# A change to a kernel

A Trainium2 kernel in raw Bass. Each change is traced through the code before it is run; then its result is given, and at the end why.

## The inputs

From the reference program:

~~~python
kernel_name = 'mk_sandwich_d4_jaxref_r8_c25b3a'
~~~

The reference program's inputs, by name, type and shape:

~~~text
L0_attn_x: float32 [1, 2048, 128]
L0_attn_ln1_w: float32 [128]
L0_attn_ln1_b: float32 [128]
L0_attn_ln2_w: float32 [128]
L0_attn_ln2_b: float32 [128]
L0_attn_time_decay: float32 [128]
L0_attn_time_first: float32 [128]
L0_attn_tmk: float32 [128]
L0_attn_tmv: float32 [128]
L0_attn_tmr: float32 [128]
L0_attn_att_kw: float32 [128, 128]
L0_attn_att_vw: float32 [128, 128]
L0_attn_att_rw: float32 [128, 128]
L0_attn_att_ow: float32 [128, 128]
L0_attn_f_tmk: float32 [128]
L0_attn_f_tmr: float32 [128]
L0_attn_f_kw: float32 [512, 128]
L0_attn_f_rw: float32 [128, 128]
L0_attn_f_vw: float32 [128, 512]
L0_ffn_Win: float32 [128, 64]
L0_ffn_bin_: float32 [64]
L0_ffn_W1: float32 [64, 16]
L0_ffn_b1: float32 [64, 16]
L0_ffn_W2: float32 [64, 16]
L0_ffn_b2: float32 [64]
L0_ffn_Wout: float32 [64, 128]
L0_ffn_bout: float32 [128]
L1_attn_wq: float32 [128, 128]
L1_attn_wk: float32 [128, 128]
L1_attn_wv: float32 [128, 128]
L1_attn_wo: float32 [128, 128]
L1_attn_wg1: float32 [128, 8]
L1_attn_wg2: float32 [8, 128]
L1_attn_norm_w: float32 [128]
L1_ffn_k0: bool [256, 512]
L1_ffn_k1: bool [512, 512]
L1_ffn_k2: bool [512, 128]
L1_ffn_s0: float32 []
L1_ffn_s1: float32 []
L1_ffn_s2: float32 []
L2_attn_in_proj_weight: float32 [3072, 128]
L2_attn_in_proj_bias: float32 [3072]
L2_attn_out_proj_weight: float32 [128, 1024]
L2_attn_out_proj_bias: float32 [128]
L2_ffn_router_w: float32 [64, 128]
L2_ffn_e_bias: float32 [64]
L2_ffn_Wg: float32 [64, 128, 64]
L2_ffn_Wu: float32 [64, 128, 64]
L2_ffn_Wd: float32 [64, 64, 128]
L2_ffn_SWg: float32 [128, 128]
L2_ffn_SWu: float32 [128, 128]
L2_ffn_SWd: float32 [128, 128]
L3_attn_in_proj_w: float32 [512, 128]
L3_attn_conv_w: float32 [256, 1, 4]
L3_attn_conv_b: float32 [256]
L3_attn_x_proj_w: float32 [32, 256]
L3_attn_dt_proj_w: float32 [256, 256]
L3_attn_dt_proj_b: float32 [256]
L3_attn_A_log: float32 [256, 16]
L3_attn_D_param: float32 [256]
L3_attn_out_proj_w: float32 [128, 256]
L3_ffn_gate_w: float32 [16, 128]
L3_ffn_gate_bias: float32 [16]
L3_ffn_w1: float32 [16, 64, 128]
L3_ffn_w2: float32 [16, 128, 64]
L3_ffn_w3: float32 [16, 64, 128]
L3_ffn_ws1: float32 [64, 128]
L3_ffn_ws2: float32 [128, 64]
L3_ffn_ws3: float32 [64, 128]
~~~

## The kernel

This version passes the check below. Parts that the changes do not touch are left out, as marked.

~~~python
from contextlib import ExitStack, contextmanager
import concourse.bass as bass
import numpy as np
from concourse import mybir
P = 128
T = 2048
N = 512
CHUNKS = T // N
TILES = N // P
PAD = 4
LEAD = 3
F32 = mybir.dt.float32
# ... lines 13 to 19 left out
NORMS = ["pre0", "ln1", "ln2", "post0", "pre1", "post1", "pre2", "rms", "post2", "pre3", "post3",
         "pre4", "post4", "pre5", "post5", "pre6", "post6", "pre7", "post7"]
NORM = {name: i for i, name in enumerate(NORMS)}
# ... lines 23 to 28 left out
LAYOUT = [
    [("kw", 128), ("vw", 128), ("rw", 128), ("ow", 128), ("frw", 128), ("fkw", 512), ("fvw", 512),
     ("vec", 12)],
# ... lines 32 to 52 left out
def cols(c, off=0, n=N):
    return bass.ds(c * N + off, n) if not isinstance(c, int) else slice(c * N + off, c * N + off + n)
class Chain:
# ... lines 56 to 60 left out
    def wait(self, but=0):
        self.eng.wait_ge(self.sem, self.reg + (self.n - but))
    @contextmanager
    def each(self, count, per):
        start, reg = self.n, self.reg
        with self.eng.Fori(0, count) as i:
            self.reg = reg + i * per
            yield i
        assert self.n - start == per, (self.n - start, per)
        self.reg = reg
        self.n = start + count * per
def y_before(layer):
    return CHUNKS * (1 + sum(k not in CENTRED for k in range(layer)))
def hold(eng, sem, value):
    if not isinstance(value, int) or value > 0:
        eng.wait_ge(sem, value)
        if not isinstance(value, int):
            eng.nop(nofuse=True)
def at_least(eng, sem, value):
    if not isinstance(value, int) or value > 0:
        eng.wait_ge(sem, value)
def sandwich(nc, x, out, weights, bools, moe0, moe1, consts, selectors, rope):
    ctx = ExitStack()
    with ctx:
        def sb(name, shape, dt=F32):
            return ctx.enter_context(nc.sbuf_tensor(name, shape, dt))
# ... lines 87 to 93 stand in the diff
            q_bank2 k_bank2 g1_bank g2_bank k2_ready sigq_ready q_used g1_ready gate_ready
            m_ready md_ready me_ready s_ready rs_ready vb_bank vb_used st_ready
            qm_ready qm_used og_ready nrm_ready wo_bank setup2
            f_setup a1_bank a1_relu a2_bank a2_relu a3_bank
            comb_bank comb_ready
            lg_bank lg_ready sc_bank coef_ready ct_bank ct_ready
            g_bank u_bank sg_ready t_ready hid_ready e_done
            coef_stored coef_loaded0 coef_loaded1
            a_ready xs_bank xs_ready conv_ready xa_ready z_bank z_ready dt_bank dt_ready dl_ready du_ready bc_bank bc_read bcp_ready
            bb_bank cb_bank bs_ready da_ready db_ready hs_done hc_ready sum_done carry_saved
            x_hi_ready x_split gu_hi_ready gu_split d_hi_ready d_split hh_ready hl_ready
            sc_copied qr_ready fx_split a1_split a2_split
            yt_ready yg_ready mo_bank mo_ready sum_ready back_ready""".split()
        s = {n: ctx.enter_context(nc.semaphore(n)) for n in names}
        resid = sb("resid", [P, T])
        mean0 = sb("mean0", [P, T])
        normed = sb("normed", [P, T])
        y = sb("y", [P, T])
        sq = sb("sq", [P, T])
        rstd = sb("rstd", [P, T])
        tmp = sb("tmp", [P, T])
        with nc.sbuf_tensor("g", [P, 13, T + PAD], F32) as g:
            pass
        parts = sb("parts", [P, 13, T + PAD], F32R)
        arena = [sb(f"arena{i}", [P, ARENA[i]]) for i in range(2)]
        kbool_words = arena[1][:, 3100:3100 + 896].bitcast(mybir.dt.uint32)
# ... lines 120 to 122 left out
        neg_ident = sb("neg_ident", [P, P])
        coef_dram = nc.dram_tensor("coef_scratch", (80, T), F32).ap()
        small = sb("small", [P, 64])
        carry = sb("carry", [P, 32])
        ps = ctx.enter_context(nc.psum_tensor("ps", [P, 8, N], F32))
        ident, centring, averaging = (const[:, i * 128:(i + 1) * 128] for i in range(3))
        sel_bc = sel
        def W(layer, name, a=0, b=None):
            lo, hi = AT[layer][name]
            return arena[layer % 2][:, lo + a:(hi if b is None else lo + b)]
        def derived(layer, a, b):
            return arena[layer % 2][:, WIDTH[layer] + a:WIDTH[layer] + b]
        def G(i, c, off=0, n=N):
            return g[:, i, cols(c, off, n)]
        def turned(a, n_experts):
            per_bank = N // n_experts
            at = (a % per_bank) * n_experts
            return ps[:, 4 + a // per_bank, at:at + n_experts]
        def nam_hidden(j):
            return g[:, j // 4, (j % 4) * N:(j % 4 + 1) * N]
        def nam_parts(j):
            return [parts[:, k + j // 4, (j % 4) * N:(j % 4 + 1) * N] for k in (2, 4)]
        def nam_lo_of(j):
            return "nam_lo_dve" if j % 2 == 0 else "nam_lo_pool"
        def two_of(a, b, k):
            return g[:, a if k % 4 < 2 else b, 2 * (k % 2) * N:2 * (k % 2 + 1) * N].rearrange("p (r n) -> p r n", r=2)
        def H(c):
            return normed[:, cols(c)]
        def fast_states(e):
            home = (1, 3, 10, 5)[e // 2]
            return g[:, home, (e % 2) * 2 * N:(e % 2 + 1) * 2 * N].rearrange("p (r n) -> p r n", r=2)
        def fast_decay(c):
            return ps[:, 1 + c, :]
        def v_bank(k):
# ... lines 157 to 162 stand in the diff
        nam_b1, nam_bout = small[:, 0:8], small[:, 8:9]
        scales = small[:, 9:12]
        comb_bias, comb_sum = small[:, 12:13], small[:, 52:53]
        one = small[:, 13:14]
        eps5, eps6 = small[:, 49:50], small[:, 50:51]
        sign0, sign1, sign2 = parts[:, 6, 0:512], parts[:, 7, 0:2048], parts[:, 6, 512:1024]
        hid1 = [parts[:, k, 0:T] for k in (2, 3)]
        hid2 = [parts[:, k, 0:T] for k in (4, 5)]
        comb, comb_t = derived(4, 0, 128), derived(4, 128, 256)
        wo_normed = derived(2, 0, 128)
        wout_centred = derived(6, 0, 256)
        neg_a = small[:, 16:48]
        diag_d = g[:, 12, 1536:1792].rearrange("p (i n) -> p i n", i=2)
        sc_rows = g[:, 0, 0:T]
        coef_rows = g[0:64, 4, 0:T]
        coef_wide = [g[:, 2 + k, 0:T] for k in range(2)]
        bc_rows = g[0:96, 12, 0:1536].bitcast(BF16)
        pair_w = [g[:, 7, i * PAIR:(i + 1) * PAIR] for i in range(2)]
        x_hi, x_lo, hid_hi, hid_lo = (parts[:, k, 0:T] for k in (8, 9, 10, 11))
        w_hi = [parts[:, 12, 2 * i * PAIR:(2 * i + 1) * PAIR] for i in range(2)]
        w_lo = [parts[:, 12, (2 * i + 1) * PAIR:2 * (i + 1) * PAIR] for i in range(2)]
        x_tiles = x.rearrange("(c a p) f -> p c a f", a=TILES, p=P)
        out_tiles = out.rearrange("(c a p) f -> p c a f", a=TILES, p=P)
        x_in = g[:, 11:13, 0:1024]
        carried = carry.rearrange("p (i n) -> p i n", i=2)
        def states(k):
# ... lines 189 to 194 left out
        def _(sp):
# ... lines 196 to 201 left out
            for layer in range(LAYERS):
                if layer >= 2:
                    sp.wait_ge(s["centred"], CHUNKS * (layer + 1))
                sp.dma_start(arena[layer % 2][:, 0:WIDTH[layer]],
                             weights[:, lo:lo + WIDTH[layer]]).then_inc(s["w_loaded"], 16)
                sp.wait_ge(s["w_loaded"], 16 * (layer + 1))
# ... lines 208 to 250 left out
        def _(pe):
            def mm(o, lhsT, rhs, start=True, stop=True, **kw):
                return nc.tensor.matmul(o, lhsT, rhs, start=start, stop=stop, **kw)
# ... lines 254 to 258 left out
                by = "sq_act" if name in ACT_SQUARES else "sq_pool"
                k = (ACT_SQUARES if name in ACT_SQUARES else POOL_SQUARES).index(name)
                for c in range(CHUNKS):
                    pe.wait_ge(s[by], k * CHUNKS + c + 1)
                    mm(ps[:, bank + c, :], matrix, sq[:, cols(c)]).then_inc(s["var_ready"], 1)
            def boundary(layer):
                if layer not in CENTRED:
                    centre(y_before(layer), lambda c: y[:, cols(c)], 0)
                if layer == 3:
                    pe.wait_ge(s["comb_ready"], 2)
                variance(f"post{layer}")
                if layer + 1 < LAYERS:
                    variance(f"pre{layer + 1}")
            def h(layer, c):
                pe.wait_ge(s["h_ready"], layer * CHUNKS + c + 1)
            def three_passes(o, w, x, start=True, stop=True):
                mm(o, w[0], x[0], start, False, skip_group_check=True)
                mm(o, w[0], x[1], False, False, skip_group_check=True)
                return mm(o, w[1], x[0], False, stop, skip_group_check=True)
            pe.wait_ge(s["consts_loaded"], 16)
            for c in range(CHUNKS):
                pe.wait_ge(s["x_loaded"], 16 * CHUNKS)
                for a in range(TILES):
                    last = nc.tensor.transpose(ps[:, c, a * P:(a + 1) * P],
                                               x_in[:, c // 2, (c % 2) * 512 + a * P:(c % 2) * 512 + (a + 1) * P],
                                               ident)
# ... lines 285 to 290 stand in the diff
                return mm(o, last_w[w], G(0, c, 0), False, True)
# ... lines 292 to 311 stand in the diff
            for c in range(CHUNKS):
                pe.wait_ge(s["rw_ready"], c + 1)
                mm(ps[:, c, :], W(0, "ow"), G(4, c)).then_inc(s["ow_bank"], 1)
            for c in range(CHUNKS):
                pe.wait_ge(s["x1_ready"], c + 1)
                mm(ps[:, 4 + c, :], centring, G(5, c)).then_inc(s["centred"], 1)
            variance("ln2", 0)
            for c in range(CHUNKS):
                pe.wait_ge(s["mix_ready"], c + 1)
                mm(ps[:, c, :], W(0, "frw"), G(4, c)).then_inc(s["fr_bank"], 1)
            pe.wait_ge(s["sr2_ready"], CHUNKS)
            for c in range(CHUNKS):
                pe.wait_ge(s["relu_ready"], 4 * c)
                for m in range(4):
                    mm(ps[:, m, :], W(0, "fkw", m * 128, m * 128 + 128), G(2, c)).then_inc(s["fk_bank"], 1)
                for m in range(4):
                    pe.wait_ge(s["kk_ready"], 4 * c + m + 1)
                    last = mm(ps[:, 4 + c, :], W(0, "fvw", m * 128, m * 128 + 128),
                              g[:, 7, m * N:(m + 1) * N], m == 0, m == 3)
                last.then_inc(s["fv_bank"], 1)
            boundary(0)
            pe.wait_ge(s["w_loaded"], 32)
            pe.wait_ge(s["nam_setup"], 1)
            h(1, 3)
            mm(ps[:, 7, 0:1], W(1, "wout")[0:64], W(1, "b2")[0:64]).then_inc(s["nam_bias_bank"], 1)
# ... lines 337 to 346 left out
            pe.wait_ge(s["w_loaded"], 48)
# ... lines 348 to 360 left out
            def spread_v(k):
# ... lines 362 to 364 left out
                mm(ps[:, v_bank(k), :], W(2, "wv", e * 128, e * 128 + 128), H(c)).then_inc(s["vb_bank"], 1)
# ... lines 366 to 385 left out
            pe.wait_ge(s["x_ready"], 4 * CHUNKS)
# ... lines 387 to 399 left out
            for c in range(CHUNKS):
# ... lines 401 to 412 left out
                else:
                    pe.wait_ge(s["w_loaded"], 80)
# ... lines 415 to 436 left out
            def experts(layer, n_experts, pairs, order, r0):
                pe.wait_ge(s["w_loaded"], 16 * (layer + 1))
# ... lines 439 to 442 left out
                pe.wait_ge(s["x_ready"], CHUNKS * (layer + 1))
                for c in range(CHUNKS):
                    pe.wait_ge(s["lg_ready"], CHUNKS * order + c + 1)
                    for a in range(c * TILES, (c + 1) * TILES):
                        last = nc.tensor.transpose(turned(a, n_experts), sc_rows[0:n_experts, a * P:(a + 1) * P],
                                                   ident[0:n_experts, 0:n_experts])
# ... lines 449 to 480 left out
                for c in range(CHUNKS):
                    for a in range(TILES):
                        at = (c * TILES + a) * n_experts
                        last = nc.tensor.transpose(ps[0:n_experts, 4 + c, a * P:(a + 1) * P],
                                                   y[:, at:at + n_experts], ident)
# ... lines 486 to 496 left out
            pe.wait_ge(s["w_loaded"], 7 * 16)
# ... lines 498 to 532 left out
            def sum_n(nb, step, stop=False):
                pe.wait_ge(s["hc_ready"], step + 1)
                for i in range(2):
                    last = mm(ps[:, i, :], ident, tmp[:, (2 * nb + i) * N:(2 * nb + i + 1) * N], False, stop,
# ... lines 537 to 541 left out
            pe.sem_inc(s["sum_done"], 2)
# ... lines 543 to 577 left out
            for c in range(CHUNKS):
                pe.wait_ge(s["sum_ready"], c + 1)
                for a in range(TILES):
                    last = nc.tensor.transpose(ps[:, 4 + c, a * P:(a + 1) * P],
                                               g[:, 9, c * N + a * P:c * N + (a + 1) * P], ident)
                last.then_inc(s["raw_ready"], 1)
        @block.scalar
        def _(act):
            chain = Chain(act, s["act_chain"])
            def f(o, i, func, **kw):
                return nc.scalar.activation(o, i, func, **kw)
            def use_log_exp():
                act.preload_act_table_set("natural_log_exp_and_others")
            def square(name, src, sem, base, **bias):
                k = ACT_SQUARES.index(name)
                for c in range(CHUNKS):
                    act.wait_ge(s[sem], base + c + 1)
                    f(sq[:, cols(c)], src(c), ACT.Square, **bias).then_inc(s["sq_act"], 1)
            def rstd_of(name, eps, bank=4):
                k = NORM[name]
                for c in range(CHUNKS):
                    act.wait_ge(s["var_ready"], k * CHUNKS + c + 1)
                    chain(f(rstd[:, cols(c)], ps[:, bank + c, :], ACT.Ln, bias=eps))
                    chain.wait()
                    f(rstd[:, cols(c)], rstd[:, cols(c)], ACT.Exp, scale=-0.5).then_inc(s["rstd_ready"], 1)
            def boundary(layer):
                square(f"post{layer}", lambda c: ps[:, c, :], "centred", CHUNKS * (layer + 2),
                       **(dict(bias=comb_bias) if layer == 4 else {}))
                rstd_of(f"post{layer}", eps5)
                if layer + 1 < LAYERS:
                    rstd_of(f"pre{layer + 1}", eps5)
            use_log_exp()
            act.wait_ge(s["zeroed"], 1)
# ... lines 611 to 624 stand in the diff
                last.then_inc(s[used], 1)
                act.wait_ge(s[used], c + 1)
                pair = g[:, slot:slot + 2, cols(c)]
                f(pair, pair, ACT.Exp, scale=-1.0).then_inc(s[done], 1)
            for c in range(CHUNKS):
                act.wait_ge(s["kd_bank"], c + 1)
                clipped_exps(c, 11, small[:, 15:16], small[:, 14:15], "eb_clipped", "eb_ready")
                clipped_exps(c, 1, W(0, "vec", 7, 8), neg_bonus, "kd_used", "ee_ready")
            for c in range(CHUNKS):
                act.wait_ge(s["r_bank"], c + 1)
                f(G(7, c), ps[:, c, :], ACT.Sigmoid, bias=r_bias).then_inc(s["sr_ready"], 1)
            use_log_exp()
            for c in range(CHUNKS):
                act.wait_ge(s["den_ready"], c + 1)
                chain(f(y[:, cols(c)], y[:, cols(c)], ACT.Ln))
                chain.wait()
                f(y[:, cols(c)], y[:, cols(c)], ACT.Exp, scale=-1.0).then_inc(s["rd_ready"], 1)
            square("ln2", lambda c: ps[:, 4 + c, :], "centred", CHUNKS)
            rstd_of("ln2", eps5, 0)
            for c in range(CHUNKS):
                act.wait_ge(s["fr_bank"], c + 1)
                f(G(8, c), ps[:, c, :], ACT.Sigmoid).then_inc(s["sr2_ready"], 1)
            use_log_exp()
            for c in range(CHUNKS):
                act.wait_ge(s["kk_ready"], 4 * c)
                for m in range(4):
# ... lines 651 to 659 left out
            for c in range(CHUNKS):
                act.wait_ge(s["nam_s_bank"], c + 1)
                for j in range(8):
                    if c:
                        act.wait_ge(s[nam_lo_of(j)], 4 * (c - 1) + j // 2 + 1)
                    f(nam_hidden(j), ps[:, c, :], ACT.Relu,
                      scale=W(1, "w1", j, j + 1), bias=nam_b1[:, j:j + 1]).then_inc(s["nam_relu"], 1)
# ... lines 667 to 670 left out
            for c in range(CHUNKS):
                act.wait_ge(s["k_bank2"], c + 1)
                f(G(0, c), ps[:, c, :], ACT.Copy).then_inc(s["k2_ready"], 1)
                act.wait_ge(s["q_bank2"], c + 1)
                f(G(5, c), ps[:, 4 + c, :], ACT.Sigmoid).then_inc(s["sigq_ready"], 1)
            for c in range(CHUNKS):
                act.wait_ge(s["g1_bank"], c + 1)
                f(tmp[0:8, cols(c)], ps[0:8, c, :], ACT.Copy).then_inc(s["g1_ready"], 1)
# ... lines 679 to 682 left out
            for c in range(CHUNKS):
                act.wait_ge(s["md_ready"], c + 1)
                f(G(3, c), G(3, c), ACT.Exp)
                f(G(4, c), G(4, c), ACT.Exp).then_inc(s["me_ready"], 1)
            for c in range(CHUNKS):
                act.wait_ge(s["s_ready"], c + 1)
                chain(f(rstd[:, cols(c)], G(2, c, 1), ACT.Ln))
                chain.wait()
                f(rstd[:, cols(c)], rstd[:, cols(c)], ACT.Exp, scale=-1.0).then_inc(s["rs_ready"], 1)
# ... lines 692 to 695 left out
            def first(c):
                act.wait_ge(s["a1_split"], 4 * c)
                for m in range(4):
                    act.wait_ge(s["a1_bank"], 4 * c + m + 1)
                    f(g[:, 0, m * N:(m + 1) * N], ps[:, m, :], ACT.Relu, scale=scales[:, 0:1])\
                        .then_inc(s["a1_relu"], 1)
            first(0)
            for c in range(CHUNKS):
                act.wait_ge(s["a2_split"], 4 * c)
                for m in range(4):
                    act.wait_ge(s["a2_bank"], 4 * c + m + 1)
                    f(g[:, 1, m * N:(m + 1) * N], ps[:, 4 + m, :], ACT.Relu, scale=scales[:, 1:2])\
# ... lines 708 to 710 left out
                else:
                    act.wait_ge(s["comb_bank"], 1)
                    f(comb_t, ps[:, 0, 0:128], ACT.Copy)
                    f(comb_sum, ps[:, 1, 0:1], ACT.Identity, bias=W(4, "bo")).then_inc(s["comb_ready"], 1)
                act.wait_ge(s["a3_bank"], c + 1)
                f(y[:, cols(c)], ps[:, 7, :], ACT.Copy, scale=scales[:, 2:3]).then_inc(s["y_ready"], 1)
            act.wait_ge(s["comb_bank"], 2)
            f(comb, ps[:, 6, 0:128], ACT.Copy)
            f(comb_bias, ps[:, 5, 0:1], ACT.Copy).then_inc(s["comb_ready"], 1)
            boundary(3)
            boundary(4)
            def experts(layer, n_experts, pairs, order, r0):
                base1, base0 = (0, 0) if layer == 5 else (17, 16)
                for c in range(CHUNKS):
                    act.wait_ge(s["h_ready"], CHUNKS * layer + c + 1)
                    f(x_hi[:, cols(c)], H(c), ACT.Copy).then_inc(s["x_hi_ready"], 1)
                    act.wait_ge(s["lg_bank"], CHUNKS * order + c + 1)
                    f(sc_rows[0:n_experts, cols(c)], ps[0:n_experts, c, :], ACT.Sigmoid).then_inc(s["lg_ready"], 1)
                def gate_up_hi(r, slot, loaded):
                    act.wait_ge(s[f"pair_loaded{slot}"], loaded)
                    at_least(act, s["u_bank"], 4 * r - 4)
                    f(w_hi[slot][:, 0:256], pair_w[slot][:, 0:256], ACT.Copy).then_inc(s["gu_hi_ready"], 1)
                def down_hi(r, slot):
                    at_least(act, s["e_done"], 4 * r - 4)
                    f(w_hi[slot][:, 256:384], pair_w[slot][:, 256:384], ACT.Copy).then_inc(s["d_hi_ready"], 1)
# ... lines 736 to 740 left out
                def hidden_hi(n, c):
                    act.wait_ge(s["hid_ready"], n + 1)
                    at_least(act, s["e_done"], n - 3)
                    f(hid_hi[:, cols(c)], g[:, 6, (c % 2) * N:(c % 2 + 1) * N], ACT.Copy).then_inc(s["hh_ready"], 1)
# ... lines 745 to 757 left out
                f(g[:, 1, 0:w], ps[:, 4:6, :].rearrange("p b n -> p (b n)")[:, 0:w], ACT.Copy)\
                    .then_inc(s["sc_copied"], 1)
                round_of(r0, 1, 16 * (base0 + 1))
                for c in range(CHUNKS):
                    act.wait_ge(s["ct_bank"], CHUNKS * order + c + 1)
                    f(coef_rows[0:n_experts, cols(c)], ps[0:n_experts, 4 + c, :], ACT.Copy)\
# ... lines 764 to 771 left out
                for c in range(CHUNKS):
                    act.wait_ge(s["e_done"], CHUNKS * (r0 + pairs) + c + 1)
                    f(y[:, cols(c)], ps[:, c, :], ACT.Copy).then_inc(s["y_ready"], 1)
            experts(5, 64, 32, 0, 0)
            boundary(5)
            act.wait_ge(s["w_loaded"], 7 * 16)
            act.wait_ge(s["a_ready"], 1)
            f(neg_a, W(6, "a_log"), ACT.Exp).then_inc(s["a_ready"], 1)
            for c in range(CHUNKS):
                for i in range(2):
                    act.wait_ge(s["xs_bank"], 2 * c + i + 1)
                    f(g[:, 8 + i, cols(c, LEAD)], ps[:, 4 * i + c, :], ACT.Copy).then_inc(s["xs_ready"], 1)
# ... lines 784 to 791 left out
            for c in range(CHUNKS):
                for i in (1, 0):
# ... lines 794 to 796 left out
                    chain.wait()
                    chain(f(G(8 + i, c), G(8 + i, c), ACT.Exp, scale=-1.0))
                    chain.wait()
                    f(G(8 + i, c), G(8 + i, c), ACT.Ln, bias=one).then_inc(s["dt_ready"], 1)
            act.wait_ge(s["mo_bank"], 1)
            f(wout_centred, ps[:, 0, 0:256], ACT.Copy).then_inc(s["mo_ready"], 1)
            act.wait_ge(s["dl_ready"], CHUNKS)
            act.wait_ge(s["a_ready"], 3)
            def state_step(c, k, n, saved=None):
# ... lines 806 to 809 left out
                f(g[:, 8, k * N:(k + 1) * N], ps[:, B_BANK, :], ACT.Copy).then_inc(s["bs_ready"], 1)
                hold(act, s["hs_done"], step + 1)
                for i in range(2):
                    f(decays(nb, i), G(4 + i, c), ACT.Exp,
                      scale=neg_a[:, bass.ds(n + 16 * i, 1)]).then_inc(s["da_ready"], 1)
                if saved is not None:
                    f(carried[:, :, bass.ds(saved, 1)], states((k + 2) % 4)[:, :, N - 1:N], ACT.Copy)\
# ... lines 817 to 823 left out
            def sums_out(c):
                hold(act, s["sum_done"], 16 * c + 18)
                for i in range(2):
                    f(G(i, c), ps[:, i, :], ACT.Copy).then_inc(s["yt_ready"], 1)
            act.sem_inc(s["yt_ready"], 1)
            for n in (0, 1):
                state_step(0, n, n)
            with act.Fori(0, CHUNKS - 1) as c:
                states_2_to_15(c)
                for n in (0, 1):
                    state_step(c + 1, n, n, 14 + n)
                sums_out(c)
            states_2_to_15(CHUNKS - 1)
            sums_out(CHUNKS - 1)
            boundary(6)
            experts(7, 16, 8, 1, 33)
            boundary(7)
            for c in range(CHUNKS):
                act.wait_ge(s["raw_ready"], CHUNKS + c + 1)
                f(G(10, c), ps[:, 4 + c, :], ACT.Copy).then_inc(s["back_ready"], 1)
        @block.gpsimd
        def _(pool):
            pv = nc.gpsimd
            def square(name, src, sem, base):
                for c in range(CHUNKS):
                    pool.wait_ge(s[sem], base + c + 1)
                    pv.tensor_tensor(sq[:, cols(c)], src(c), src(c), ALU.mult).then_inc(s["sq_pool"], 1)
            def R(c):
                return resid[:, cols(c)]
            square("pre0", R, "x_ready", 0)
            square("ln1", H, "h_ready", 0)
            def token_shift(base):
# ... lines 856 to 861 stand in the diff
                    pool.wait_ge(s["x_hi_ready"], CHUNKS * order + c + 1)
                    pv.tensor_tensor(x_lo[:, cols(c)], H(c), x_hi[:, cols(c)].bitcast(F32), ALU.subtract)\
                        .then_inc(s["x_split"], 1)
                def weights_lo(r, slot, a, b, ready, done):
                    pool.wait_ge(s[ready], r + 1)
                    pv.tensor_tensor(w_lo[slot][:, a:b], pair_w[slot][:, a:b], w_hi[slot][:, a:b].bitcast(F32),
                                     ALU.subtract).then_inc(s[done], 1)
                def gate_up_lo(r, slot):
                    weights_lo(r, slot, 0, 256, "gu_hi_ready", "gu_split")
                def down_lo(r, slot):
                    weights_lo(r, slot, 256, 384, "d_hi_ready", "d_split")
                def round_of(r, slot, following=True):
                    for c in range(CHUNKS):
                        if following and c == 1:
                            gate_up_lo(r + 1, 1 - slot)
                        pool.wait_ge(s["hh_ready"], 4 * r + (c + 1))
                        pv.tensor_tensor(hid_lo[:, cols(c)], g[:, 6, (c % 2) * N:(c % 2 + 1) * N],
                                         hid_hi[:, cols(c)].bitcast(F32), ALU.subtract).then_inc(s["hl_ready"], 1)
                    if following:
                        down_lo(r + 1, 1 - slot)
                gate_up_lo(r0, 1)
                down_lo(r0, 1)
                round_of(r0, 1)
                round_of(r0 + 1, 0)
                with pool.Fori(0, pairs // 2 - 1) as i:
# ... lines 887 to 889 left out
            for layer in range(1, LAYERS):
                square(f"pre{layer}", R, "x_ready", CHUNKS * layer)
                if layer == 1:
                    for c in range(CHUNKS):
                        for j in range(1, 8, 2):
                            hi, lo = nam_parts(j)
                            pool.wait_ge(s["nam_hi"], 4 * c + j // 2 + 1)
                            pv.tensor_tensor(lo, nam_hidden(j), hi.bitcast(F32), ALU.subtract)\
# ... lines 898 to 902 left out
                if layer == 2:
                    for c in range(CHUNKS):
                        pool.wait_ge(s["m_ready"], c + 1)
                        pv.tensor_tensor(G(3, c), G(1, c, 0), G(1, c, 1), ALU.subtract)
                        pv.tensor_tensor(G(4, c), G(0, c), G(1, c, 1), ALU.subtract).then_inc(s["md_ready"], 1)
                    pool.wait_ge(s["rope_loaded"], 16)
                    for c in range(CHUNKS):
                        pool.wait_ge(s["q_used"], c + 1)
                        pv.tensor_tensor(G(8, c), G(5, c), G(10, c), ALU.mult)
                        pv.tensor_tensor(G(9, c), G(5, c), G(11, c), ALU.mult).then_inc(s["qr_ready"], 1)
                    pool.wait_ge(s["qr_ready"], CHUNKS)
                    for c in range(CHUNKS):
                        for e in range(8):
# ... lines 916 to 919 left out
                            pv.tensor_tensor(
                                g[:, 2, 2 * par * N:(2 * par + 2) * N].rearrange("p (r n) -> p r n", r=2),
                                fast_states(e), g[:, 8:10, cols(c)], ALU.mult).then_inc(s["qm_ready"], 1)
                if layer == 6:
                    pool.wait_ge(s["du_ready"], CHUNKS)
                    pool.sem_inc(s["db_ready"], 4)
                    with pool.Fori(0, CHUNKS) as c:
                        with pool.Fori(0, 4) as m:
                            for k in range(4):
# ... lines 929 to 932 left out
                                pv.tensor_tensor(
                                    g[:, 10, 2 * nb * N:(2 * nb + 2) * N].rearrange("p (i n) -> p i n", i=2),
                                    g[:, 6:8, cols(c)],
                                    g[:, 8:9, k * N:(k + 1) * N].to_broadcast([P, 2, N]),
                                    ALU.mult).then_inc(s["db_ready"], 1)
        @block.vector
        def _(dve):
            v = nc.vector
            chain = Chain(dve, s["dve_chain"])
            def tt(o, a, b, op=ALU.mult):
                return v.tensor_tensor(o, a, b, op)
            def scale_by_rstd(name, o, src, done):
                for c in range(CHUNKS):
                    dve.wait_ge(s["rstd_ready"], NORM[name] * CHUNKS + c + 1)
                    tt(o(c), src(c), rstd[:, cols(c)]).then_inc(s[done], 1)
            def R(c):
                return resid[:, cols(c)]
            def boundary(layer):
                for c in range(CHUNKS):
                    dve.wait_ge(s["rstd_ready"], NORM[f"post{layer}"] * CHUNKS + c + 1)
                    if layer == 4:
                        chain(v.scalar_tensor_tensor(tmp[:, cols(c)], ps[:, c, :], comb_bias, rstd[:, cols(c)],
                                                     ALU.add, ALU.mult))
                    else:
                        chain(tt(tmp[:, cols(c)], ps[:, c, :], rstd[:, cols(c)]))
                    chain.wait()
                    tt(R(c), R(c), tmp[:, cols(c)], ALU.add).then_inc(s["x_ready"], 1)
                if layer + 1 < LAYERS:
                    scale_by_rstd(f"pre{layer + 1}", H, R, "h_ready")
            for k, value in ((13, 1.0), (49, 1e-5), (50, 1e-6)):
                v.memset(small[:, k:k + 1], value)
            v.memset(g[:, 0, 0:1], 0.0)
            v.memset(g[:, 8, 0:1], -1e38)
# ... lines 966 to 1005 stand in the diff
                chain(v.scalar_tensor_tensor(G(3, c), ps[:, 4 + c, :], v_bias, G(12, c), ALU.add, ALU.mult))
                chain(v.tensor_tensor_scan(G(10, c, 1), G(11, c), G(12, c), g[:, 10, cols(c, 0, 1)],
                                           ALU.mult, ALU.add))
# ... lines 1009 to 1014 stand in the diff
                tt(y[:, cols(c)], y[:, cols(c)], G(2, c), ALU.add).then_inc(s["den_ready"], 1)
                chain(tt(G(4, c), G(1, c), G(9, c, 0)))
# ... lines 1017 to 1032 stand in the diff
                chain(tt(tmp[:, cols(c)], ps[:, 4 + c, :], rstd[:, cols(c)]))
                chain.wait()
                v.tensor_scalar(G(0, c, 1), tmp[:, cols(c)], ln2_w, ln2_b, ALU.mult, ALU.add)\
                    .then_inc(s["h1_ready"], 1)
            for c in range(CHUNKS):
                dve.wait_ge(s["d_ready"], c + 1)
                mix(G(2, c), f_tmk, c)
                mix(G(4, c), f_tmr, c).then_inc(s["mix_ready"], 1)
            for c in range(CHUNKS):
                dve.wait_ge(s["fv_bank"], c)
                for m in range(4):
                    dve.wait_ge(s["relu_ready"], 4 * c + m + 1)
                    tt(g[:, 7, m * N:(m + 1) * N], g[:, 6, m * N:(m + 1) * N], g[:, 6, m * N:(m + 1) * N])\
                        .then_inc(s["kk_ready"], 1)
            for c in range(CHUNKS):
                dve.wait_ge(s["sr2_ready"], c + 1)
                dve.wait_ge(s["fv_bank"], c + 1)
                chain(tt(tmp[:, cols(c)], G(8, c), ps[:, 4 + c, :]))
                chain.wait()
                tt(y[:, cols(c)], G(5, c), tmp[:, cols(c)], ALU.add).then_inc(s["y_ready"], 1)
            dve.wait_ge(s["w_loaded"], 32)
            v.scalar_tensor_tensor(nam_b1, W(1, "w1"), W(1, "bin"), W(1, "b1"), ALU.mult, ALU.add)
            for j in range(8):
                last = v.tensor_scalar(nam_wout[j], W(1, "wout"), W(1, "w2", j, j + 1), None, ALU.mult)
            chain(last)
            chain.wait()
            chain(v.tensor_copy(nam_w[0], derived(1, 0, 1024)))
            chain.wait()
            tt(nam_w[1], derived(1, 0, 1024), nam_w[0].bitcast(F32), ALU.subtract).then_inc(s["nam_setup"], 1)
            boundary(0)
            for c in range(CHUNKS):
                for j in range(8):
# ... lines 1065 to 1072 left out
                    chain.wait()
                    hi, lo = nam_parts(j - 1)
                    tt(lo, nam_hidden(j - 1), hi.bitcast(F32), ALU.subtract).then_inc(s["nam_lo_dve"], 1)
            boundary(1)
            dve.wait_ge(s["w_loaded"], 48)
            v.memset(g[:, 1, 0:1], 0.0)
            chain(v.memset(g[:, 2, 0:1], 1.0))
            chain.wait()
# ... lines 1081 to 1088 left out
            for c in range(CHUNKS):
                dve.wait_ge(s["me_ready"], c + 1)
                v.tensor_tensor_scan(G(2, c, 1), G(3, c), G(4, c), g[:, 2, cols(c, 0, 1)],
                                     ALU.mult, ALU.add).then_inc(s["s_ready"], 1)
                dve.wait_ge(s["s_ready"], c + 1)
            dve.wait_ge(s["wo_bank"], 1)
            v.tensor_scalar(wo_normed, ps[:, 7, 0:128], W(2, "norm_w"), None, ALU.mult).then_inc(s["setup2"], 1)
            dve.wait_ge(s["rope_loaded"], 16)
            for c in range(CHUNKS):
                dve.wait_ge(s["rs_ready"], c + 1)
                chain(tt(G(4, c), G(4, c), rstd[:, cols(c)]))
                chain.wait()
                chain(v.tensor_scalar(fast_decay(c), G(4, c), -1.0, 1.0, ALU.mult, ALU.add))
                tt(G(6, c), G(4, c), G(10, c))
                chain(tt(G(7, c), G(4, c), G(11, c)))
            chain.wait()
            dve.wait_ge(s["qr_ready"], CHUNKS)
            def inputs(k):
                dve.wait_ge(s["vb_bank"], k + 1)
                tt(two_of(0, 11, k), g[:, 6:8, cols(k // 8)],
                   ps[:, v_bank(k):v_bank(k) + 1, :].to_broadcast([P, 2, N])).then_inc(s["vb_used"], 1)
            inputs(0)
            for k in range(8 * CHUNKS):
# ... lines 1112 to 1118 left out
                for r in range(2):
                    state = fast_states(e)[:, r, :]
                    last = v.tensor_tensor_scan(state, fast_decay(c), two_of(0, 11, k)[:, r, :],
                                                state[:, N - 1:N] if c else 0.0, ALU.mult, ALU.add)
# ... lines 1123 to 1127 left out
            dve.wait_ge(s["w_loaded"], 64)
            dve.wait_ge(s["bools_loaded"], 16)
            tt(sign0, kbool[:, 0:512], kbool[:, 512:1024], ALU.subtract)
            v.tensor_scalar(sign1, kbool[:, 1024:3072], 2.0, -1.0, ALU.mult, ALU.add)
            v.tensor_scalar(sign2, kbool[:, 3072:3584], 2.0, -1.0, ALU.mult, ALU.add)
            v.tensor_scalar(scales[:, 0:1], W(3, "s", 0, 1), 4.0, None, ALU.mult)
            v.tensor_scalar(scales[:, 1:2], W(3, "s", 1, 2), 2.0, None, ALU.mult)
            v.tensor_copy(scales[:, 2:3], W(3, "s", 2, 3)).then_inc(s["f_setup"], 1)
            boundary(2)
            def split(o, src):
                chain(v.tensor_copy(o[0], src))
                chain.wait()
                return tt(o[1], src, o[0].bitcast(F32), ALU.subtract)
# ... lines 1141 to 1159 left out
            def experts(layer, E, pairs, groups, keep_groups, top, order, r0):
# ... lines 1161 to 1185 left out
                def step(ins):
                    chain(ins)
                    chain.wait()
# ... lines 1189 to 1204 left out
                dve.wait_ge(s["w_loaded"], 16 * (layer + 1))
                dve.wait_ge(s["sc_bank"], order + 1)
                dve.wait_ge(s["sc_copied"], order + 1)
                step(tt(by(biased, E), by(score, E), bias.unsqueeze(1).to_broadcast([P, tiles, E]), ALU.add))
                step(v.tensor_reduce(best, by(biased, size), AX_X, ALU.max))
                if layer == 5:
                    step(tt(by(equal, size), by(biased, size), over(best, size), ALU.is_equal))
                    step(v.tensor_reduce(count, by(equal, size), AX_X, ALU.add))
                    step(v.scalar_tensor_tensor(others, equal, -BIG, biased, ALU.mult, ALU.add))
# ... lines 1214 to 1216 left out
                    step(v.tensor_scalar(two, two, -1.0, BIG, ALU.add, ALU.mult))
                    step(tt(group, group, two, ALU.add))
                    step(tt(second, second, group, ALU.max))
                    step(tt(group, best, second, ALU.add))
# ... lines 1221 to 1230 left out
                step(tt(better, better, ahead, ALU.add))
                glu(4 * r0 + 2, 2)
                glu(4 * r0 + 3, 3)
                step(v.tensor_reduce(keep, by(better, groups), AX_X, ALU.add))
# ... lines 1235 to 1245 left out
                else:
                    step(v.tensor_scalar(keep, keep, -1.0, BIG, ALU.add, ALU.mult))
                    step(tt(by(kept, size), by(kept, size), over(keep, size), ALU.add))
# ... lines 1249 to 1258 left out
                weighted = v.scalar_tensor_tensor(coef, replaced, BIG, score, ALU.is_equal, ALU.mult)
# ... lines 1260 to 1263 left out
                if layer == 5:
                    step(v.tensor_reduce(total, by(coef, E), AX_X, ALU.add))
                    step(v.tensor_scalar(total, total, 1e-20, None, ALU.add))
                    step(v.reciprocal(share, total))
                    step(v.tensor_scalar(share, share, 2.5, None, ALU.mult))
# ... lines 1269 to 1277 left out
            dve.wait_ge(s["w_loaded"], 7 * 16)
            v.tensor_scalar(W(6, "a_log"), W(6, "a_log"), 80.0, None, ALU.min).then_inc(s["a_ready"], 1)
            dve.wait_ge(s["a_ready"], 2)
            v.tensor_scalar(neg_a, neg_a, -1.0, None, ALU.mult).then_inc(s["a_ready"], 1)
            for i in range(2):
                v.tensor_scalar(diag_d[:, i, :], ident, W(6, "d", i, i + 1), None, ALU.mult)
            chain(v.memset(g[:, 8:10, 0:LEAD], 0.0))
            chain.wait()
            for c in range(CHUNKS):
                dve.wait_ge(s["xs_ready"], 2 * c + 2)
                for j in range(4):
                    for i in range(2):
                        window, tap = g[:, 8 + i, cols(c, j)], W(6, "conv", 4 * i + j, 4 * i + j + 1)
                        if j == 0:
                            chain(v.tensor_scalar(G(4 + i, c), window, tap, None, ALU.mult))
                            continue
                        chain.wait(but=0 if (j, i) == (3, 1) else 1)
                        last = v.scalar_tensor_tensor(G(4 + i, c), window, tap, G(4 + i, c), ALU.mult, ALU.add)
# ... lines 1296 to 1302 left out
            def b_and_c(c):
# ... lines 1304 to 1306 left out
                chain.wait()
                v.tensor_tensor(rest, ps[0:96, c, :], high, ALU.subtract).then_inc(s["bc_read"], 1)
                dve.wait_ge(s["bc_read"], c + 1)
                chain(v.tensor_copy(mid, rest))
                chain.wait()
                chain(v.tensor_copy(high[32:64], mid[32:64]))
                v.tensor_tensor(high[64:96], rest[64:96], mid[64:96], ALU.subtract).then_inc(s["bcp_ready"], 1)
            b_and_c(0)
            for c in range(CHUNKS):
# ... lines 1316 to 1318 left out
                tt(g[:, 4:6, cols(c)], g[:, 8:10, cols(c)], g[:, 10:12, cols(c)], ALU.add)\
# ... lines 1320 to 1322 left out
            chain.wait()
            dve.wait_ge(s["bcp_ready"], CHUNKS)
            dve.sem_inc(s["hs_done"], 2)
            dve.sem_inc(s["carry_saved"], 4)
            def scan(k, n, step):
# ... lines 1328 to 1330 left out
                for i in range(2):
                    at = slice((2 * (k % 2) + i) * N, (2 * (k % 2) + i + 1) * N)
                    ins = v.tensor_tensor_scan(states(k)[:, i, :], decays(k % 2, i), g[:, 10, at],
                                               carry[:, bass.ds(n + 16 * i, 1)], ALU.mult, ALU.add)
# ... lines 1335 to 1359 left out
            for c in range(CHUNKS):
                dve.wait_ge(s["x_ready"], LAYERS * CHUNKS + c + 1)
                tt(G(9, c), R(c), mean0[:, cols(c)], ALU.add).then_inc(s["sum_ready"], 1)
def kernel(**inputs):
# ... lines 1364 to 1393 left out
    packed = [
        dict(kw=L(0, "att_kw").T, vw=L(0, "att_vw").T, rw=L(0, "att_rw").T, ow=L(0, "att_ow").T,
             frw=L(0, "f_rw").T, fkw=L(0, "f_kw").T, fvw=tiled(L(0, "f_vw").T),
             vec=_np.stack([L(0, n) for n in ("ln1_w", "ln1_b", "ln2_w", "ln2_b", "tmk", "tmv", "tmr",
                                              "time_first", "f_tmk", "f_tmr", "time_decay")]
# ... lines 1399 to 1426 left out
        E, Hn, I = gate.shape
# ... lines 1428 to 1464 left out
~~~

## The check

Each version is built for the chip and then run in the instruction-level simulator with its race detector on. The run must end, and the outputs must be finite and agree with the reference within bounds. A version can fail by a data race, a semaphore race, a deadlock, NaN or inf, wrong values, a read of memory that it has not written, or a refusal by the build. The simulator fills memory that was never written with NaN and refuses most reads of bytes that still belong to an earlier tile.

## Change 1, to the kernel above

~~~diff
--- before.py
+++ after.py
@@ -87,7 +87,7 @@
         names = """w_loaded bools_loaded sel_loaded consts_loaded x_loaded rope_loaded pair_loaded0 pair_loaded1
             out_stored y_ready x_ready h_ready centred sq_act sq_pool var_ready rstd_ready
             dve_chain act_chain zeroed raw_ready
-            h1_ready d_ready mix_ready k_bank v_bank r_bank sr_ready pp_ready mixed_ready bias_bank bias_ready
+            h1_ready d_ready mix_ready k_bank v_bank r_bank sr_ready pp_ready rest_ready decay_negated mixed_ready bias_bank bias_ready srd_ready
             kd_bank kd_used eb_clipped eb_ready ee_ready den_ready rd_ready rw_ready decay_ready ow_bank x1_ready
             fr_bank fk_bank relu_ready kk_ready fv_bank sr2_ready
             nam_s_bank nam_relu nam_used nam_hi nam_lo_dve nam_lo_pool nam_setup nam_bias_bank nam_bias
@@ -157,6 +157,7 @@
             return 5 + k % 3
         now_w = {w: derived(0, 256 * i, 256 * i + 128) for i, w in enumerate(("kw", "vw", "rw"))}
         last_w = {w: derived(0, 256 * i + 128, 256 * i + 256) for i, w in enumerate(("kw", "vw", "rw"))}
+        rest_of = {w: small[:, 56 + i:57 + i] for i, w in enumerate(("kw", "vw", "rw"))}
         v_bias, r_bias, neg_bonus = small[:, 53:54], small[:, 54:55], small[:, 55:56]
         nam_wout = [derived(1, j * 128, (j + 1) * 128) for j in range(8)]
         nam_w = [parts[:, 12, k * 1024:(k + 1) * 1024] for k in range(2)]
@@ -285,6 +286,10 @@
                 last.then_inc(s["raw_ready"], 1)
             centre(0, lambda c: y[:, cols(c)], 4)
             variance("pre0", 0)
+            pe.wait_ge(s["w_loaded"], 16)
+            pe.wait_ge(s["x_ready"], CHUNKS)
+            mm(ps[:, 7, 0:1], W(0, "vw"), W(0, "vec", 1, 2))
+            mm(ps[:, 7, 1:2], W(0, "rw"), W(0, "vec", 1, 2)).then_inc(s["bias_bank"], 1)
             variance("ln1", 0)
             def shifted(o, w, c):
                 mm(o, now_w[w], G(0, c, 1), True, False)
@@ -292,20 +297,19 @@
             def less_last_max(c):
                 pe.wait_ge(s["pp_ready"], c + 1)
                 mm(ps[:, c, :], neg_ident[:, :], G(8, c, 0), False, True, skip_group_check=True).then_inc(s["kd_bank"], 1)
-            pe.wait_ge(s["w_loaded"], 16)
-            pe.wait_ge(s["x_ready"], CHUNKS)
-            mm(ps[:, 7, 0:1], W(0, "vw"), W(0, "vec", 1, 2))
-            mm(ps[:, 7, 1:2], W(0, "rw"), W(0, "vec", 1, 2)).then_inc(s["bias_bank"], 1)
+            def k_of(c):
+                pe.wait_ge(s["h1_ready"], c + 1)
+                shifted(ps[:, c, :], "kw", c).then_inc(s["k_bank"], 1)
+            pe.wait_ge(s["rest_ready"], 1)
             pe.wait_ge(s["mixed_ready"], 1)
-            pe.wait_ge(s["bias_ready"], 1)
-            for c in range(CHUNKS):
-                pe.wait_ge(s["h1_ready"], c + 1)
-                pe.wait_ge(s["rstd_ready"], CHUNKS * (NORM["ln1"] + 1))
-                shifted(ps[:, c, :], "kw", c).then_inc(s["k_bank"], 1)
-                if c:
-                    less_last_max(c - 1)
+            k_of(0)
+            for c in range(CHUNKS):
+                if c + 1 < CHUNKS:
+                    k_of(c + 1)
+                less_last_max(c)
+                if c == CHUNKS - 1:
+                    pe.wait_ge(s["bias_ready"], 1)
                 shifted(ps[:, 4 + c, :], "vw", c).then_inc(s["v_bank"], 1)
-            less_last_max(CHUNKS - 1)
             for c in range(CHUNKS):
                 pe.wait_ge(s["kd_used"], c + 1)
                 shifted(ps[:, c, :], "rw", c).then_inc(s["r_bank"], 1)
@@ -611,14 +615,19 @@
             for c in range(CHUNKS):
                 act.wait_ge(s["raw_ready"], c + 1)
                 f(y[:, cols(c)], ps[:, c, :], ACT.Copy).then_inc(s["y_ready"], 1)
+            act.wait_ge(s["w_loaded"], 16)
+            f(small[:, 15:16], W(0, "vec", 10, 11), ACT.Exp).then_inc(s["decay_ready"], 1)
+            act.wait_ge(s["rest_ready"], 1)
+            for w, k in (("kw", 4), ("vw", 5), ("rw", 6)):
+                f(now_w[w], W(0, w), ACT.Copy, scale=W(0, "vec", k, k + 1))
+                last = f(last_w[w], W(0, w), ACT.Copy, scale=rest_of[w])
+            last.then_inc(s["mixed_ready"], 1)
             rstd_of("pre0", eps5, 0)
             rstd_of("ln1", eps5, 0)
-            act.wait_ge(s["w_loaded"], 16)
-            f(small[:, 15:16], W(0, "vec", 10, 11), ACT.Exp).then_inc(s["decay_ready"], 1)
             act.wait_ge(s["bias_bank"], 1)
             f(v_bias, ps[:, 7, 0:1], ACT.Copy)
             f(r_bias, ps[:, 7, 1:2], ACT.Copy).then_inc(s["bias_ready"], 1)
-            act.wait_ge(s["mixed_ready"], 1)
+            act.wait_ge(s["decay_negated"], 1)
             def clipped_exps(c, slot, over, under, used, done):
                 f(G(slot, c), ps[:, c, :], ACT.Relu, bias=over)
                 last = f(G(slot + 1, c), ps[:, c, :], ACT.Relu, scale=-1.0, bias=under)
@@ -856,6 +865,10 @@
                 for c in range(CHUNKS):
                     pool.wait_ge(s["h1_ready"], base + c + 1)
                     pv.tensor_tensor(G(1, c), G(0, c, 1), G(0, c, 0), ALU.subtract).then_inc(s["d_ready"], 1)
+            for c in range(CHUNKS):
+                pool.wait_ge(s["sr_ready"], c + 1)
+                pool.wait_ge(s["rd_ready"], c + 1)
+                pv.tensor_tensor(G(7, c), G(7, c), y[:, cols(c)], ALU.mult).then_inc(s["srd_ready"], 1)
             token_shift(CHUNKS)
             def experts(layer, pairs, order, r0):
                 for c in range(CHUNKS):
@@ -966,40 +979,40 @@
             v.memset(g[:, 9:11, 0:1], 0.0)
             chain(v.memset(carry[:, :], 0.0))
             v.memset(small[:, 51:52], 0.0).then_inc(s["zeroed"], 1)
+            vec = [W(0, "vec", k, k + 1) for k in range(12)]
+            ln1_w, ln1_b, ln2_w, ln2_b, tmk, tmv, tmr, bonus, f_tmk, f_tmr = vec[:10]
+            w_decay = small[:, 14:15]
             dve.wait_ge(s["consts_loaded"], 16)
+            v.tensor_scalar(neg_ident[:, :], ident, -1.0, None, ALU.mult)
+            dve.wait_ge(s["w_loaded"], 16)
+            for w, amount in (("kw", tmk), ("vw", tmv), ("rw", tmr)):
+                v.tensor_scalar(rest_of[w], amount, -1.0, 1.0, ALU.mult, ALU.add)
+            v.tensor_scalar(neg_bonus, bonus, -1.0, None, ALU.mult)
+            chain(v.tensor_scalar(g[:, 0, 0:1], ln1_b, -1.0, None, ALU.mult))
+            chain.wait()
+            dve.sem_inc(s["rest_ready"], 1)
             for c in range(CHUNKS):
                 dve.wait_ge(s["centred"], c + 1)
                 tt(mean0[:, cols(c)], y[:, cols(c)], ps[:, 4 + c, :], ALU.subtract)
                 v.tensor_copy(R(c), ps[:, 4 + c, :]).then_inc(s["x_ready"], 1)
             scale_by_rstd("pre0", H, R, "h_ready")
-            vec = [W(0, "vec", k, k + 1) for k in range(12)]
-            ln1_w, ln1_b, ln2_w, ln2_b, tmk, tmv, tmr, bonus, f_tmk, f_tmr = vec[:10]
-            w_decay = small[:, 14:15]
             dve.wait_ge(s["decay_ready"], 1)
-            chain(v.tensor_scalar(w_decay, small[:, 15:16], -1.0, None, ALU.mult))
-            dve.wait_ge(s["w_loaded"], 16)
-            for w, amount in (("kw", tmk), ("vw", tmv), ("rw", tmr)):
-                v.tensor_scalar(now_w[w], W(0, w), amount, None, ALU.mult)
-                chain(v.tensor_scalar(last_w[w], W(0, w), amount, None, ALU.mult))
-            chain.wait()
-            for w in ("kw", "vw", "rw"):
-                v.tensor_tensor(last_w[w], W(0, w), last_w[w], ALU.subtract)
-            v.tensor_scalar(neg_ident[:, :], ident, -1.0, None, ALU.mult)
-            v.tensor_scalar(neg_bonus, bonus, -1.0, None, ALU.mult)
-            v.tensor_scalar(g[:, 0, 0:1], ln1_b, -1.0, None, ALU.mult).then_inc(s["mixed_ready"], 1)
+            v.tensor_scalar(w_decay, small[:, 15:16], -1.0, None, ALU.mult).then_inc(s["decay_negated"], 1)
             for c in range(CHUNKS):
                 dve.wait_ge(s["rstd_ready"], NORM["ln1"] * CHUNKS + c + 1)
                 v.scalar_tensor_tensor(G(0, c, 1), H(c), ln1_w, rstd[:, cols(c)], ALU.mult, ALU.mult)\
                     .then_inc(s["h1_ready"], 1)
             def mix(o, amount, c):
                 return v.scalar_tensor_tensor(o, G(1, c), amount, G(0, c, 0), ALU.mult, ALU.add)
-            for c in range(CHUNKS):
+            def running_max(c):
                 dve.wait_ge(s["k_bank"], c + 1)
                 if c:
                     dve.wait_ge(s["pp_ready"], c)
+                else:
+                    dve.wait_ge(s["decay_negated"], 1)
                 v.tensor_tensor_scan(G(8, c, 1), w_decay.to_broadcast([P, N]), ps[:, c, :],
                                      g[:, 8, cols(c, 0, 1)], ALU.add, ALU.max).then_inc(s["pp_ready"], 1)
-            for c in range(CHUNKS):
+            def average(c):
                 dve.wait_ge(s["eb_ready"], c + 1)
                 dve.wait_ge(s["v_bank"], c + 1)
                 dve.wait_ge(s["bias_ready"], 1)
@@ -1009,6 +1022,8 @@
                 chain.wait()
                 chain(v.tensor_tensor_scan(G(9, c, 1), G(11, c), G(3, c), g[:, 9, cols(c, 0, 1)],
                                            ALU.mult, ALU.add))
+                if c + 2 < CHUNKS:
+                    running_max(c + 2)
                 dve.wait_ge(s["ee_ready"], c + 1)
                 chain(tt(y[:, cols(c)], G(1, c), G(10, c, 0)))
                 chain.wait()
@@ -1017,16 +1032,25 @@
                 chain(v.scalar_tensor_tensor(tmp[:, cols(c)], ps[:, 4 + c, :], v_bias, G(2, c), ALU.add, ALU.mult))
                 chain.wait()
                 chain(tt(G(4, c), G(4, c), tmp[:, cols(c)], ALU.add))
-            for c in range(CHUNKS):
-                chain.wait()
-                dve.wait_ge(s["rd_ready"], c + 1)
-                chain(tt(G(4, c), G(4, c), y[:, cols(c)]))
-                chain.wait()
-                dve.wait_ge(s["sr_ready"], c + 1)
+            def gated(c):
+                if c == 0:
+                    chain.wait()
+                dve.wait_ge(s["srd_ready"], c + 1)
                 tt(G(4, c), G(4, c), G(7, c)).then_inc(s["rw_ready"], 1)
-            for c in range(CHUNKS):
+            def add_to_x(c):
                 dve.wait_ge(s["ow_bank"], c + 1)
                 tt(G(5, c), H(c), ps[:, c, :], ALU.add).then_inc(s["x1_ready"], 1)
+            running_max(0)
+            running_max(1)
+            for c in range(CHUNKS):
+                average(c)
+            gated(0)
+            gated(1)
+            gated(2)
+            add_to_x(0)
+            gated(3)
+            for c in range(1, CHUNKS):
+                add_to_x(c)
             v.memset(g[:, 0, 0:1], 0.0)
             for c in range(CHUNKS):
                 dve.wait_ge(s["rstd_ready"], NORM["ln2"] * CHUNKS + c + 1)
~~~

### Trace

1. Hunks in order.
- Names: adds `rest_ready`, `decay_negated`, `srd_ready`.
- `rest_of`: three columns, `small[:, 56:59]`.
- PE: bias matmuls into bank 7 move before `variance("ln1", 0)`. The k/v loop is reordered with `k_of`, the wait on all of ln1's `rstd_ready` goes, and `bias_ready` is awaited only at c=3.
- ACT: decay Exp and the mixed weights move ahead of `rstd_of("pre0")`, and `decay_negated` replaces `mixed_ready` before the clipped exps.
- Pool: a new product in `G(7, c)`.
- DVE: `rest_of`, `neg_ident`, `neg_bonus` and g[:,0,0:1] are written early. running_max, average, gated and add_to_x are interleaved.

2. Columns 56 to 58 lie inside `small = sb("small", [P, 64])`. Printed neighbours are 49 to 55 and 16:48, so nothing printed overlaps. DVE writes `rest_of` after `w_loaded` 16. ACT reads it as a [P,1] scale after `rest_ready`. `ACT.Copy` with such a scale already occurs in the kernel with `scales[:, 2:3]`.

3. Is `rest_ready` raised too early? It is a sequencer increment, `dve.sem_inc`, which the Trainium skill's PSUM page warns is no completion signal by itself. Here `chain(v.tensor_scalar(g[:, 0, 0:1], ...))` followed by `chain.wait()` precedes it. The chain counts the carry memset and this write, so the wait holds until the last write completes. `neg_ident`, `rest_of` and `neg_bonus` are earlier on the same FIFO engine, so they are covered.

4. g[:,0,0:1] is memset to 0.0 and then overwritten, with no DVE completion wait between. Could the older write land last? Both are DVE writes in one strict FIFO queue, with four or more DVE instructions and two DMA waits between them. The second does not read the first's bytes, so the documented stale read-after-write does not arise. Whether the detector objects to this pair is not printed; it stays a small residue.

5. Bias matmuls: bank 7 held the centring result of c=3. `pe.wait_ge(s["x_ready"], CHUNKS)` follows DVE's `tt(mean0...)` and `tensor_copy(R(c))`, both readers of banks 4 to 7, so bank 7 is free. pre0's variance is in banks 0 to 3. The second bias matmul clears bits in bank 7 but not the data of column 0, and nothing accumulates there. ACT reads both columns after `bias_bank` 1, then raises `bias_ready`. PE's next write of bank 7 is the v matmul at c=3, behind `bias_ready`; v at c=0,1,2 uses banks 4, 5, 6. Closed.

6. The removed wait on `rstd_ready` protected banks 0 to 3 from k while ACT read ln1's variance. Does anything replace it? `k_of(c)` waits `h1_ready` c+1; that DVE write waits `NORM["ln1"] * CHUNKS + c + 1`. That increment belongs to ACT's Exp, issued after `chain.wait()` on the Ln that read bank c. So bank c is free for k of c, chunk by chunk. k at c=1 can run while ACT reads bank 2: different banks.

7. Mixed weights: ACT writes six derived slices, and the last increments `mixed_ready`; ACT finishes in order, and PE waits for it before `k_of(0)`. The algebra is unchanged: now = W*mu, last = W*(1-mu). ACT waits `rest_ready` before rstd pre0, while DVE reaches `rest_ready` needing only consts and weights, not `centred`. No cycle. ACT's raw copies come before this, so `y_ready` still feeds centring. The SP lines supply these DMAs.

8. Decay: ACT writes small 15 and raises `decay_ready`; DVE writes small 14 and raises `decay_negated`. ACT waits that before clipped_exps, which reads 14, 15 and `neg_bonus`, all earlier DVE work. DVE's own running_max(0) also waits `decay_negated`, closing the same-engine read. DVE meets `decay_ready` only after scale_by_rstd pre0, which ACT serves later in its own order.

9. Deadlock by hand. PE: k0, k1, less0, v0, k2, less1, v1, k3, less2, v2, less3, v3. DVE: max0 (k 1), max1 (k 2), average(0) with max2, average(1) with max3, average(2), average(3). less0 needs pp 1 and less1 needs pp 2, both available from the first two maxima. less2 needs pp 3, from max2 inside average(0), after v_bank 1, `eb_ready` 1 and k_bank 3; v0, less0 and k2 precede less2. less3 needs pp 4, in average(1), needing v_bank 2 and `eb_ready` 2 (less1); both precede less2. average(2) needs v2, issued before less3; average(3) needs v3, last. `ee_ready` is ACT's own sequence after kd. v3's `bias_ready` comes from ACT before its exps. No cycle.

10. In bank c, DVE's scan reads between k and less; less waits pp c+1, k precedes it, and k of c+1 is in another bank. The accumulation in bank c continues over writes to other banks, so its bits survive.

11. running_max inserted in average waits pp c for its carry column and adds no `chain` increments. Later waits therefore keep the right counts, and besides reading `w_decay` the scan touches slot 8 and bank c+2 only.

12. Pool product: `G(7, c)` is ACT's sigmoid (`sr_ready` c+1), and y cols c is ACT's reciprocal (`rd_ready` c+1). Both are awaited, both are SBUF, no PSUM on Pool. It sits before `token_shift(CHUNKS)`, whose h1 counts come after x1, so it does not block. gated(c) waits `srd_ready` c+1; gated(0)'s chain.wait covers all four final `G(4, c)` adds.

13. ow writes bank c after `rw_ready` c+1. Through `srd_ready` this implies `sr_ready` c+1, so ACT's read of r in bank c is done. gated(0..2), add_to_x(0), gated(3): add_to_x(0) needs ow 1, which needs only rw 1 and the r loop, itself needing `kd_used` 4. PE's ow c=3 waits for gated(3), with no dependence backwards. rw and x1 counts rise in chunk order. Centring waits x1 c+1 and overwrites banks 4+c after average's reads.

14. Forecast: the riskiest new access is k into bank c while ACT still reads ln1 variance, closed by `h1_ready` c+1 resting on `rstd_ready`. The memset overwrite in step 4 is the remaining doubt, along with unseen users of small 56:59. The version is expected to pass.

Verdict before the run: it passes the check (chance of passing: 84 in 100).

### Result

The version failed with a data race.

~~~text
RaceCondition: Single-core race (core 0)
WRITE(g) without proper synchronization with prior op WRITE(g) which is DVE instruction #4, but this WRITE is only synchronized with DVE instructions through #0.
Prior Instruction I-4633 : DVE Memset out=[dt.float32@g_set:[[26676, 128], [1, 1]]] mode=Const constant=0 
Current Instruction I-4645 : DVE TensorScalarPtr out=[dt.float32@g_set:[[26676, 128], [1, 1]]] in=[dt.float32@arena0_set+1665:[[4096, 128], [1, 1]], -1] op0=AluOpType.mult reverse0=False op1=AluOpType.bypass reverse1=False apply_transpose=False is_tensor_scalar_addr=False is_scalar_tensor_tensor=False is_tensor_tensor_scan=False negate_second_output=False  update:S[dve_chain]++1
~~~

## Trying a fix

Step 4 named this pair but dismissed it: I-4633, memset #4 of `g[:, 0, 0:1]`, and I-4645, the early `-ln1_b` write, which knows DVE only through #0. Queue order is no completion. The old `chain.wait()` before it went; one before the write supplies the missing wait.

~~~diff
--- before.py
+++ after.py
@@ -989,4 +989,5 @@
                 v.tensor_scalar(rest_of[w], amount, -1.0, 1.0, ALU.mult, ALU.add)
             v.tensor_scalar(neg_bonus, bonus, -1.0, None, ALU.mult)
+            chain.wait()
             chain(v.tensor_scalar(g[:, 0, 0:1], ln1_b, -1.0, None, ALU.mult))
             chain.wait()
~~~

The added `chain.wait()` asks for the count of the chained `carry` memset, issued after the memset of `g[:, 0, 0:1]`, so both have completed. The `-ln1_b` write raises the chain only afterwards, and the second wait still counts it before `rest_ready`. No semaphore total changes and no other engine is waited for, so no cycle arises. The remaining risk is a later fault hidden by this one, such as an unseen user of `small[:, 56:59]`. Chance of passing: 88 in 100.

The patched version passed the check.

The run confirms that the race is gone and shows no second fault; the patched version was not run on a chip. The patch cures the fault for the check, and every part of the change stays. It gives up only the freedom to issue the `-ln1_b` write before the `carry` memset completes. By the code, and not run, the wait could also stand anywhere between that memset and the write.

## Why change 1 failed

The rule comes from the message: for two DVE writes of the same bytes, program order does not count, and a wait that covers the first write's completion, or an explicit drain, must lie between them. Before the change the write followed a `chain.wait()` after the `last_w` multiplies, whose count included the `carry` memset, issued after the column's memset. On a chip the Trainium skill calls this engine's queue strict FIFO; here nine instructions intervene.

On a chip. Only the checker objects to this; by the code and the pages no harm to the result on a chip follows (not run).

The trace in hindsight. Step 4 went wrong. It found the exact pair, but closed it on "Both are DVE writes in one strict FIFO queue" and on the second write not reading the bytes. That speaks for the order on the chip, not for the detector, and step 4 left "Whether the detector objects to this pair is not printed" as a small residue instead of a likely failure.

The only waits between the two writes in the failing version are `consts_loaded` and `w_loaded`, which DMAs raise; step 4 noted them yet did not see that neither orders DVE with itself. Step 14 named the overwrite as the remaining doubt and still expected a pass. Step 8 has a slip that changes nothing: `small[:, 15:16]` is ACT's own write, not DVE work, and ACT's read of it is ordered through `decay_ready` and `decay_negated`. The patched version keeps the changes of steps 5 to 13 unaltered, so those closings agree with its result.

To carry over. When a write moves earlier on an engine, look for an earlier write of the same bytes on that engine and for a wait between the two that covers the earlier write's completion. A wait on a DMA supplies it only if that DMA was itself ordered after the earlier write. The race detector does not accept DVE's queue order here, while the two matmuls of `shifted`, which write one bank with no wait between them, pass.
